# A change to a kernel

A Trainium2 kernel in raw Bass. Each change is traced through the code before it is run; then its result is given, and at the end why.

## The inputs

From the reference program:

~~~python
kernel_name = 'mk_sandwich_d1_jaxref_r8_0d89ff'
~~~

The reference program's inputs, by name, type and shape:

~~~text
L0_attn_x: float32 [16, 256, 128]
L0_attn_w_qkv: float32 [128, 384]
L0_attn_w_out: float32 [128, 128]
L0_attn_b_out: float32 [128]
L0_ffn_ln1_w: float32 [2, 128]
L0_ffn_ln1_b: float32 [2, 128]
L0_ffn_ln2_w: float32 [2, 128]
L0_ffn_ln2_b: float32 [2, 128]
L0_ffn_wq: float32 [2, 128, 128]
L0_ffn_wk: float32 [2, 128, 128]
L0_ffn_wv: float32 [2, 128, 128]
L0_ffn_wo: float32 [2, 128, 128]
L0_ffn_bq: float32 [2, 128]
L0_ffn_bk: float32 [2, 128]
L0_ffn_bv: float32 [2, 128]
L0_ffn_bo: float32 [2, 128]
L0_ffn_gate_w: float32 [2, 128, 8]
L0_ffn_gate_b: float32 [2, 8]
L0_ffn_e_w1: float32 [2, 8, 128, 512]
L0_ffn_e_b1: float32 [2, 8, 512]
L0_ffn_e_w2: float32 [2, 8, 512, 128]
L0_ffn_e_b2: float32 [2, 8, 128]
~~~

## The kernel

This version passes the check below. Parts that the changes do not touch are left out, as marked.

~~~python
from contextlib import ExitStack
import numpy as np
import concourse.bass as bass
from concourse import mybir
ALU = mybir.AluOpType
ACT = mybir.ActivationFunctionType
AX = mybir.AxisListType
F32 = mybir.dt.float32
BF16 = mybir.dt.bfloat16
I32 = mybir.dt.int32
U32 = mybir.dt.uint32
P = 128
# ... lines 13 to 16 left out
E = 8
TOP = 2
# ... lines 19 to 28 left out
def need(eng, sem, value):
    if isinstance(value, int) and value <= 0:
        return
    eng.wait_ge(sem, value)
def build(nc, x_in, w_qk, w_v, w_o, b_qk, b_v, b_o, ln1, ln2, gate_w, gate_b, e_w1, e_b1, e_w2, e_b2, out):
    B, T, D = x_in.shape
    assert D == P and T == 2 * P and B % 2 == 0 and B >= 10
    L, _, _, DFF = e_w1.shape
    FC = DFF // P
    NT = B * 2
    MAXJ = B
    JOBS = TOP * B + E
    REG = (MAXJ + 1) * T
    pe, act, dve, pool, sp = nc.tensor, nc.scalar, nc.vector, nc.gpsimd, nc.sync
    with ExitStack() as ctx:
        def sb(name, shape, dt=F32):
            return ctx.enter_context(nc.sbuf_tensor(name, shape, dt))
        def sem(name):
            return ctx.enter_context(nc.semaphore(name))
        bank = [ctx.enter_context(nc.psum_tensor(f"bank{i}", [P, 512], F32)) for i in range(8)]
        max_bank, exp_bank = bank[0:2], bank[2:4]
        pv_bank, pre_bank, mid_bank, post_bank = bank[4:8]
# ... lines 51 to 53 left out
        f_all = sb("f_all", [P, NT, P])
        hT_all = sb("hT_all", [P, NT * P])
        wqk_s = sb("wqk_s", [P, 3, 2, P])
        wv_s = sb("wv_s", [P, 3, P])
        wo_s = sb("wo_s", [P, 3, P])
        bqk_s = sb("bqk_s", [P, 3, 2])
        bv_s = sb("bv_s", [P, 3, P])
        bo_s = sb("bo_s", [P, 3, P])
        ln1_s = sb("ln1_s", [P, 3, 2])
        ln2_s = sb("ln2_s", [P, L, 2])
        gw_s = sb("gw_s", [P, L, E])
        gb_s = sb("gb_s", [P, L, E])
# ... lines 66 to 72 stand in the diff
        ones = sb("ones", [P, P])
        power = sb("power", [P, 2])
        iota_e = sb("iota_e", [P, E])
        pre_st = sb("pre_st", [P, 2, 6])
        pre_mv = sb("pre_mv", [P, 2, 2, 2])
        pre_r = sb("pre_r", [P, 2, 2])
        xn = sb("xn", [P, 2, 2, P])
        xT = sb("xT", [P, 2, T])
        qkf = sb("qkf", [P, 2, T])
# ... lines 82 to 90 left out
        oT = sb("oT", [P, 2, NG, T])
        rden = sb("rden", [P, 2, H])
        on = sb("on", [P, 2, 2, P])
        onT = sb("onT", [P, 2, T])
        att = sb("att", [P, 2, 2, P])
        post_st = sb("post_st", [P, 2, 6])
        post_mv = sb("post_mv", [P, 2, 2, 2])
        post_r = sb("post_r", [P, 2, 2])
        st2 = sb("st2", [P, 2, 6])
        mv2 = sb("mv2", [P, 2, 2, 2])
        r2 = sb("r2", [P, 2, 2])
        hn = sb("hn", [P, 2, 2, P])
# ... lines 103 to 114 stand in the diff
        b1_job = sb("b1_job", [P, TOP, FC])
        b2_all = sb("b2_all", [P, E, P])
        before = sb("before", [P, P])
        lgt = sb("lgt", [P, 2, E])
        mx = sb("mx", [P, 2, 8])
        mi = sb("mi", [P, 2, 8], U32)
        gap_all = sb("gap_all", [P, NT])
        expert_all = sb("expert_all", [P, NT, TOP])
        place_all = sb("place_all", [P, NT, TOP])
# ... lines 124 to 131 left out
        iota_j = sb("iota_j", [P, JOBS])
        earlier = sb("earlier", [P, E, E])
        tb = prob1[:, 0].rearrange("p h q -> p (h q)")
        assert max(JOBS * E, NT * TOP * E) <= HG * P
        nj, js = sb("nj", [P, E]), sb("js", [P, E])
        total = sb("total", [P, 1])
        jt = sb("jt", [P, 5, JOBS])
        job_e, job_row = sb("job_e", [P, JOBS], I32), sb("job_row", [P, JOBS], I32)
# ... lines 140 to 145 left out
        b2_job = oT[:, 1, 2].rearrange("p (i d) -> p i d", i=2)
        y_at = sb("y_at", [P, 2, 2, TOP], U32)
        y_got = sb("y_got", [P, 2, 2, TOP, P])
        weight = sb("weight", [P, 2, 2, TOP])
        x_routed = nc.dram_tensor("x_routed", [E * REG + T, P], F32, kind="Internal").ap()
        y_routed = nc.dram_tensor("y_routed", [JOBS * T, P], F32, kind="Internal").ap()
        const_ok, waited = sem("const_ok"), sem("waited")
        vconst_ok, qstack_ok = sem("vconst_ok"), sem("qstack_ok")
        x_first, x_rest = sem("x_first"), sem("x_rest")
        small_ld = sem("small_ld")
        expert_ld = [sem("expert_ld0"), sem("expert_ld1")]
        pre_stats, pre_rstd, xn_ok = sem("pre_stats"), sem("pre_rstd"), sem("xn_ok")
        xT_ps, xT_sb, qk_ps, v_ps = sem("xT_ps"), sem("xT_sb"), sem("qk_ps"), sem("v_ps")
        qkf_sb, split, v_sb = sem("qkf_sb"), sem("split"), sem("v_sb")
        stack_dma = [sem("stack_dma0"), sem("stack_dma1")]
        row_dma = [sem("row_dma0"), sem("row_dma1")]
        max_ps, max_done, negmax = sem("max_ps"), sem("max_done"), sem("negmax")
        maxT_ps, mT_sb = sem("maxT_ps"), sem("mT_sb")
        sT_ps, exp_done, sel_done, pv_ps, ot_sb = sem("sT_ps"), sem("exp_done"), sem("sel_done"), sem("pv_ps"), sem("ot_sb")
        o1_ps, attn_n, o2_ps, onT_sb, o3_ps = sem("o1_ps"), sem("attn_n"), sem("o2_ps"), sem("onT_sb"), sem("o3_ps")
        res, post_rstd = sem("res"), sem("post_rstd")
        hT_ps, hT_sb, hT_kept, lg_ps, lg_sb = sem("hT_ps"), sem("hT_sb"), sem("hT_kept"), sem("lg_ps"), sem("lg_sb")
        gate_v, gate_a, gate_p = sem("gate_v"), sem("gate_a"), sem("gate_p")
        h_ps, gelu_done, y_ps, acc = sem("h_ps"), sem("gelu_done"), sem("y_ps"), sem("acc")
        w1_got, w2_got = sem("w1_got"), sem("w2_got")
        spread_ok = sem("spread_ok")
        top, placed, rank_ps, hk_sb = sem("top"), sem("placed"), sem("rank_ps"), sem("hk_sb")
        x_sent = [sem("x_sent0"), sem("x_sent1")]
        table, pad_dma, zeros_dma = sem("table"), sem("pad_dma"), sem("zeros_dma")
        x_got = [sem("x_got0"), sem("x_got1")]
        y_sent = [sem("y_sent0"), sem("y_sent1")]
# ... lines 177 to 185 stand in the diff
            def __init__(self, v, par, phase):
                self.v, self.par, self.phase = v, par, phase
                self.b = v - phase * B
        def item(step, d):
            n, par, phase, lo, hi = step
            if isinstance(n, int):
                v = n + d
                return Item(v, v % 2, v // B) if lo <= v < hi else None
# ... lines 194 to 197 left out
        def run_steps(eng, slot, lo, hi):
# ... lines 199 to 203 left out
            for phase in range(lo // B, hi // B):
                first, last = phase * B + (6 if phase == 1 else 4), phase * B + B - 2
                peeled(at, first)
                with eng.Fori(first, last - 1, 2) as n:
# ... lines 208 to 212 left out
        def alone(eng):
            eng.sem_inc(waited, 1)
# ... lines 215 to 283 left out
        def pe_xT(i):
            pe.wait_ge(xn_ok, 2 * i.v + 2)
            need(pe, qkf_sb, 4 * i.v)
            for j in range(2):
                m = nc.tensor.transpose(pre_bank[:, j * P:(j + 1) * P], xn[:, i.par, j], ident[:])
            m.then_inc(xT_ps, 1)
        def pe_qk(i):
            pe.wait_ge(xT_sb, i.v + 1)
            if i.v - 4 >= B if isinstance(i.v, int) else i.phase > 0:
# ... lines 293 to 302 left out
        def pe_o1(i, qb):
# ... lines 304 to 308 left out
            for g in range(NG):
                m = nc.tensor.transpose(post_bank[:, g * P:(g + 1) * P], oT[:, i.par, g, qb * P:(qb + 1) * P],
                                        ident[:])
            m.then_inc(o1_ps, 1)
        def pe_o2(i):
            pe.wait_ge(attn_n, 4 * i.v + 4)
            for qb in range(2):
                m = nc.tensor.transpose(post_bank[:, qb * P:(qb + 1) * P], on[:, i.par, qb], ident[:])
# ... lines 317 to 323 left out
        def pe_hT(i):
            pe.wait_ge(res, NRES * i.v + NRES)
            end = (2 if i.v < 2 * B else 3) * B if isinstance(i.v, int) else None
            pe.wait_ge(qkf_sb, 4 * (min(i.v + 4, end) if end else i.v + 4))
            for j in range(2):
                m = nc.tensor.transpose(pre_bank[:, T + j * P:T + (j + 1) * P], hn[:, i.par, j], ident[:])
            m.then_inc(hT_ps, 1)
        def pe_logits(i):
            pe.wait_ge(hT_sb, i.v - B + 1)
            need(pe, lg_sb, i.v - B)
            for j in range(2):
                m = nc.tensor.matmul(lg_bank[:, j * E:(j + 1) * E], hT[:, i.par, j * P:(j + 1) * P],
                                     gw_s[:, 0], start=True, stop=True)
# ... lines 337 to 347 left out
        def pe_slot(step, k):
            first = item(step, -4)
            cur, nxt, nxt2, old, older, oldest = (item(step, d) for d in (0, 1, 2, -1, -2, -3))
            (ie, ge), (iv, gv), (im, gm) = group(step, k, 2), group(step, k, 3), group(step, k, 1)
            if cur:
                pe_max(cur, k, 0)
# ... lines 354 to 367 left out
            if cur:
                pe_max(cur, k, 1)
# ... lines 370 to 377 left out
            if cur:
                pe_max(cur, k, 2)
# ... lines 380 to 409 left out
        def act_oT(i, g):
# ... lines 411 to 413 left out
            nc.scalar.copy(oT[:, i.par, g], pv_bank[:, 0:T]).then_inc(ot_sb, 1)
# ... lines 415 to 422 left out
        def act_part(i):
            act.wait_ge(split, NSPLIT * i.v + 1)
            nc.scalar.copy(parts[:, i.par, :, 1], rest[:]).then_inc(split, 1)
        def act_slot(step, k):
            cur, nxt, nxt2, old, older = (item(step, d) for d in (0, 1, 2, -1, -2))
# ... lines 428 to 438 left out
            if k == 0 and older:
                act.wait_ge(o2_ps, older.v + 1)
                need(act, o3_ps, older.v - 1)
                nc.scalar.copy(onT[:, older.par], post_bank[:, 0:T]).then_inc(onT_sb, 1)
# ... lines 443 to 446 left out
            if k == 3 and older and older.phase > 0:
# ... lines 448 to 453 left out
                nc.scalar.activation(hT[:, older.par], pre_bank[:, T:2 * T], ACT.Identity,
                                     scale=ln2_s[:, older.phase - 1, 0:1], bias=ln2_s[:, older.phase - 1, 1:2])\
# ... lines 456 to 484 left out
        def dve_norm(i, qb):
# ... lines 486 to 490 left out
            nc.vector.tensor_tensor(on[:, i.par, qb].rearrange("p (h d) -> p h d", d=HD), o[:, :, 0:HD],
                                    rden[:, qb].unsqueeze(2).to_broadcast([P, H, HD]),
                                    ALU.mult).then_inc(attn_n, 1)
        def dve_stats(src, st, s, base):
            need(dve, s, base)
            alone(dve)
            for j in range(2):
                nc.vector.bn_stats(st[:, j], src[j]).then_inc(s, 1)
        def dve_moments(st, mv, s, base):
            dve.wait_ge(s, base + 2)
            alone(dve)
            for j in range(2):
                nc.vector.bn_aggr(mv[:, j], st[:, j]).then_inc(s, 1)
        def tiles(t, i):
            return [t[:, bass.ds(2 * i.b + j, 1), :].rearrange("p a d -> p (a d)") for j in range(2)]
        def pair(t, i):
            return t[:, bass.ds(2 * i.b, 2), :]
        def dve_normal(dst, src, mv, r, s, last=1):
            for j in range(2):
                nc.vector.tensor_scalar(dst[j], src[j], mv[:, j, 0:1], r[:, j:j + 1],
                                        ALU.subtract, ALU.mult).then_inc(s, last if j else 1)
        def dve_residual(i):
            base = NRES * i.v
            dve.wait_ge(o3_ps, i.v + 1)
            nc.vector.tensor_tensor(att[:, i.par], post_bank[:, 0:T].rearrange("p (j d) -> p j d", j=2),
                                    bo_s[:, i.phase:i.phase + 1].to_broadcast([P, 2, P]),
                                    ALU.add).then_inc(res, 1)
            if i.phase > 0:
                dve.wait_ge(res, base + 1)
                nc.vector.tensor_tensor(pair(f_all, i), pair(f_all, i), att[:, i.par], ALU.add).then_inc(res, 1)
        def summed(i):
            return NRES * i.v + (2 if i.phase > 0 else 1)
        def dve_residual_stats(i):
            src = tiles(f_all, i) if i.phase > 0 else [att[:, i.par, j] for j in range(2)]
# ... lines 525 to 528 left out
        def dve_normalise(i):
            dve.wait_ge(post_rstd, NRSTD * i.v + (2 if i.phase == 0 else NRSTD))
            if i.phase > 0:
# ... lines 532 to 534 left out
                dve_normal([hn[:, i.par, j] for j in range(2)], tiles(f_all, i), post_mv[:, i.par],
# ... lines 536 to 539 left out
        def dve_x(i):
            dve.wait_ge(res, NRES * i.v + 7)
            nc.vector.tensor_tensor(pair(x_all, i), pair(x_all, i), att[:, i.par], ALU.add).then_inc(res, 1)
        def dve_f(i):
            dve.wait_ge(post_rstd, NRSTD * i.v + NRSTD)
            dve_normal(tiles(f_all, i), tiles(x_all, i), mv2[:, i.par], r2[:, i.par], res)
        def dve_values(i):
            dve.wait_ge(v_ps, i.v + 1)
            need(dve, pv_ps, 4 * (i.v - 2) + 4)
            for j in range(2):
                m = nc.vector.tensor_tensor(vaug[:, i.par, j, :, 0:HD],
                                            v_bank[:, j * P:(j + 1) * P].rearrange("p (h d) -> p h d", h=H),
                                            bv_s[:, i.phase].rearrange("p (h d) -> p h d", h=H), ALU.add)
            m.then_inc(v_sb, 1)
        def dve_logits(i):
            dve.wait_ge(lg_ps, i.v - B + 1)
            need(dve, top, NTOP * (i.v - B))
            nc.vector.tensor_tensor(lgt[:], lg_bank.rearrange("p (j e) -> p j e", j=2),
                                    gb_s[:, 0:1].to_broadcast([P, 2, E]), ALU.add).then_inc(lg_sb, 1)
        def dve_top(i, piece):
            u = i.v - B
            at = NTOP * u
            if piece == 0:
                dve.wait_ge(lg_sb, u + 1)
                need(dve, top, at)
                alone(dve)
                for j in range(2):
                    nc.vector.max(out=mx[:, j], in_=lgt[:, j]).then_inc(top, 1)
            elif piece == 1:
                dve.wait_ge(top, at + 2)
                alone(dve)
                for j in range(2):
                    nc.vector.max_index(out=mi[:, j], in_max=mx[:, j], in_values=lgt[:, j]).then_inc(top, 1)
                gap = gap_all[:, bass.ds(2 * i.b, 2)]
                nc.vector.tensor_tensor(gap, mx[:, :, 1], mx[:, :, 0], ALU.subtract).then_inc(top, 1)
            else:
                dve.wait_ge(top, at + 4)
                alone(dve)
                nc.vector.tensor_copy(expert_all[:, bass.ds(2 * i.b, 2)], mi[:, :, 0:TOP]).then_inc(top, 1)
        def dve_place(i, piece):
            u = i.v - B
            at = NPLACE * u
            expert = expert_all[:, bass.ds(2 * i.b, 2)]
            place = place_all[:, bass.ds(2 * i.b, 2)]
            if piece == 0:
                dve.wait_ge(top, NTOP * u + NTOP)
                need(dve, placed, at)
                alone(dve)
                nc.vector.tensor_copy(picked[:], expert.unsqueeze(3).to_broadcast([P, 2, TOP, E]))\
                  .then_inc(spread_ok, 1)
                dve.wait_ge(spread_ok, u + 1)
                nc.vector.tensor_tensor(onehot[:].rearrange("p t r e -> p (t r) e"),
                                        picked[:].rearrange("p t r e -> p (t r) e"),
                                        iota_e[:].unsqueeze(1).to_broadcast([P, 2 * TOP, E]),
                                        ALU.is_equal).then_inc(placed, 1)
            elif piece == 1:
                dve.wait_ge(placed, at + 1)
                need(dve, rank_ps, u)
                nc.vector.tensor_tensor(either[:], onehot[:, :, 0], onehot[:, :, 1], ALU.add).then_inc(placed, 1)
            elif piece == 2:
                dve.wait_ge(rank_ps, u + 1)
                nc.vector.tensor_tensor(places[:], rank_bank.rearrange("p (t e) -> p t e", t=2),
                                        counts[:].unsqueeze(1).to_broadcast([P, 2, E]), ALU.add)\
                  .then_inc(placed, 1)
                dve.wait_ge(placed, at + 3)
                nc.vector.tensor_tensor(counts[:], sum_bank, counts[:], ALU.add).then_inc(placed, 1)
            elif piece == 3:
                dve.wait_ge(placed, at + 4)
                for t in range(2):
                    m = nc.vector.tensor_tensor(picked[:, t], onehot[:, t],
                                                places[:, t:t + 1].to_broadcast([P, TOP, E]), ALU.mult)
                m.then_inc(placed, 1)
            elif piece == 4:
                dve.wait_ge(placed, at + 5)
                nc.vector.tensor_reduce(place, picked[:], AX.X, ALU.add).then_inc(placed, 1)
            else:
                dve.wait_ge(placed, at + 6)
                need(dve, x_sent[i.par], sent(i) - 16 * 2 * TOP)
                nc.vector.scalar_tensor_tensor(out=x_at[:, i.par], in0=expert, scalar=float(REG), in1=place,
                                               op0=ALU.mult, op1=ALU.add).then_inc(placed, 1)
        def sent(i):
            return 8 * 2 * TOP * (i.v - B + (2 if i.par == 0 else 1))
        def dve_combine(i):
# ... lines 623 to 625 left out
            alone(dve)
            nc.vector.tensor_copy(weight[:, i.par], weight_all[:, bass.ds(2 * i.b, 2)]).then_inc(combined, 1)
            dve.wait_ge(combined, 5 * u + 1)
            for r in range(TOP):
                for t, f in enumerate(tiles(f_all, i)):
                    nc.vector.scalar_tensor_tensor(out=f, in0=y_got[:, i.par, t, r],
                                                   scalar=weight[:, i.par, t, r:r + 1], in1=f,
                                                   op0=ALU.mult, op1=ALU.add).then_inc(combined, 1)
# ... lines 634 to 637 left out
        def dve_mean(i):
            dve.wait_ge(hT_sb, i.v - B + 1)
            nc.vector.tensor_reduce(hmean[:, bass.ds(i.b, 1)], hT[:, i.par], AX.X, ALU.add).then_inc(lg_sb, 1)
        def dve_input(i):
            if i.phase == 0:
                dve.wait_ge(*((x_first, 16) if isinstance(i.v, int) and i.v < 4 else (x_rest, 16)))
# ... lines 644 to 647 left out
            return tiles(x_all if i.phase == 0 else f_all, i)
        def dve_slot(step, k):
            cur, nxt, nxt2, old, older, oldest, first = (item(step, d) for d in (0, 1, 2, -1, -2, -3, -4))
            im, gm = group(step, k, 1)
            ranked, placing = oldest and oldest.phase == 1, first and first.phase == 1
            if cur:
                dve_reduce(cur, k, 0)
# ... lines 655 to 660 left out
            if k == 3 and nxt2:
                dve.wait_ge(pre_rstd, 2 * nxt2.v + 2)
                need(dve, xT_ps, nxt2.v - 1)
                dve_normal([xn[:, nxt2.par, j] for j in range(2)], tiles(x_all if nxt2.phase == 0 else f_all, nxt2),
# ... lines 665 to 671 left out
            if cur:
                dve_reduce(cur, k, 1)
# ... lines 674 to 692 left out
            if cur:
                dve_reduce(cur, k, 2)
                dve_split_max(cur, k)
# ... lines 696 to 718 left out
        def pool_rstd(mv, r, s, base, last=1):
            alone(pool)
            nc.gpsimd.tensor_scalar(r, mv[:, :, 1], EPS, None, ALU.add).then_inc(s, 1)
            pool.wait_ge(s, base + 1)
            nc.gpsimd.tensor_tensor(r, r, power[:], ALU.pow).then_inc(s, last)
        def pool_select(i, g, u):
            pool.wait_ge(exp_done, unit(i, g, 2 * u))
            alone(pool)
# ... lines 727 to 729 left out
        def pool_rest(i):
# ... lines 731 to 733 left out
            alone(pool)
            nc.gpsimd.tensor_tensor(rest[:], qkf[:], parts[:, i.par, :, 0], ALU.subtract).then_inc(split, 1)
        def pool_part(i):
            pool.wait_ge(split, NSPLIT * i.v + 2)
            alone(pool)
            nc.gpsimd.tensor_tensor(parts[:, i.par, :, 2], rest[:], parts[:, i.par, :, 1],
                                    ALU.subtract).then_inc(split, 1)
        def pool_send(i):
            pool.wait_ge(placed, NPLACE * (i.v - B) + NPLACE)
            pool.wait_ge(hk_sb, i.v - B + 1)
            alone(pool)
            for t in range(2):
                for r in range(TOP):
                    nc.gpsimd.indirect_dma_start(
                        x_routed, bass.IndirectOffsetOnAxis(ap=x_at[:, i.par, t, r:r + 1], axis=0),
                        hk[:, i.par, t], None).then_inc(x_sent[i.par], 16)
        def pool_fetch(i):
            u = i.v - 2 * B
            pool.wait_ge(table, NTABLE)
            if isinstance(i.v, int) and i.b < 2:
                for par in range(2):
                    pool.wait_ge(y_sent[par], 8 * JOBS)
            need(pool, combined, 5 * (u - 1))
            need(pool, y_fetch[i.par], fetched(i) - 16 * 2 * TOP)
            alone(pool)
            nc.gpsimd.tensor_copy(y_at[:, i.par], y_at_all[:, bass.ds(2 * i.b, 2)]).then_inc(fetch_at, 1)
            pool.wait_ge(fetch_at, u + 1)
            alone(pool)
            for t in range(2):
                for r in range(TOP):
                    nc.gpsimd.indirect_dma_start(
                        y_got[:, i.par, t, r], None, y_routed,
                        bass.IndirectOffsetOnAxis(ap=y_at[:, i.par, t, r:r + 1], axis=0))\
                        .then_inc(y_fetch[i.par], 16)
        def pool_slot(step, k):
# ... lines 769 to 791 left out
            if k == 0 and oldest and oldest.phase == 2:
                pool.wait_ge(hT_sb, oldest.v - B + 1)
                nc.gpsimd.tensor_copy(hT_all[:, bass.ds(oldest.b * T, T)], hT[:, oldest.par]).then_inc(hT_kept, 1)
            if k == 3 and first and first.phase == 1:
                pool_send(first)
            if k == 3 and oldest and oldest.phase == 1:
                pool.wait_ge(res, NRES * oldest.v + NRES)
                need(pool, x_sent[oldest.par], sent(oldest) - 16 * 2 * TOP)
                alone(pool)
                nc.gpsimd.tensor_copy(hk[:, oldest.par], hn[:, oldest.par]).then_inc(hk_sb, 1)
        def sp_stack(i):
            sp.wait_ge(split, NSPLIT * i.v + NSPLIT)
            need(sp, sT_ps, 12 * (i.v - 2) + 12)
            alone(sp)
# ... lines 806 to 809 left out
        def sp_slot(step, k):
            nxt = item(step, 1)
            im, gm = group(step, k, 1)
            if im:
                sp.wait_ge(mT_sb, 4 * im.v + gm + 1)
                alone(sp)
                need(sp, sT_ps, 12 * (im.v - 2) + 3 * gm + 3)
                alone(sp)
                sp.dma_start(stack[SHIFT:P, im.par, HG * gm:HG * (gm + 1), 0],
                             mT[:, gm % 2, :]).then_inc(row_dma[gm % 2], 16)
            if k == 2 and nxt:
# ... lines 821 to 827 stand in the diff
            def step(ins):
                n[0] += 1
                ins.then_inc(table, 1)
                dve.wait_ge(table, n[0])
            def view(shape):
                size = int(np.prod(shape[1:]))
                names = "abc"[:len(shape) - 1]
                spec = "p (" + " ".join(names) + ") -> p " + " ".join(names)
# ... lines 836 to 838 left out
            step(nc.vector.tensor_copy(t, counts[:].unsqueeze(2).to_broadcast([P, E, MAXJ])))
            step(nc.vector.scalar_tensor_tensor(out=t, in0=t, scalar=1.0 / T,
                                                in1=iota_j[:, 0:MAXJ].unsqueeze(1).to_broadcast([P, E, MAXJ]),
                                                op0=ALU.mult, op1=ALU.is_gt))
            step(nc.vector.tensor_reduce(nj[:], t, AX.X, ALU.add))
            t = view([P, E, E])
            step(nc.vector.tensor_tensor(t, earlier[:], nj[:].unsqueeze(1).to_broadcast([P, E, E]), ALU.mult))
            step(nc.vector.tensor_reduce(js[:], t, AX.X, ALU.add))
            step(nc.vector.tensor_tensor(total[:], js[:, E - 1:E], nj[:, E - 1:E], ALU.add))
            t = view([P, JOBS, E])
            mask, start, row, spare, idle = (jt[:, i] for i in range(5))
            jobs_wide = iota_j[:].unsqueeze(2).to_broadcast([P, JOBS, E])
            starts = js[:].unsqueeze(1).to_broadcast([P, JOBS, E])
            step(nc.vector.tensor_tensor(t, jobs_wide, starts, ALU.is_ge))
            step(nc.vector.tensor_reduce(mask, t, AX.X, ALU.add))
            step(nc.vector.tensor_tensor(t, t, starts, ALU.mult))
            step(nc.vector.tensor_reduce(start, t, AX.X, ALU.max))
            step(nc.vector.tensor_scalar(job_e[:], mask, 1.0, None, ALU.subtract))
            step(nc.vector.tensor_tensor(row, iota_j[:], start, ALU.subtract))
            step(nc.vector.tensor_scalar(spare, mask, 1.0, float(REG), ALU.subtract, ALU.mult))
            step(nc.vector.scalar_tensor_tensor(out=row, in0=row, scalar=float(T), in1=spare, op0=ALU.mult,
                                                op1=ALU.add))
            step(nc.vector.tensor_tensor(idle, iota_j[:], total[:].to_broadcast([P, JOBS]), ALU.is_ge))
            step(nc.vector.tensor_scalar(row, row, float(E * REG), None, ALU.min))
            step(nc.vector.scalar_tensor_tensor(out=job_row[:], in0=idle, scalar=float(E * REG), in1=row,
                                                op0=ALU.mult, op1=ALU.max))
            step(nc.vector.scalar_tensor_tensor(out=pad_row[:], in0=iota_e[:], scalar=float(REG), in1=counts[:],
                                                op0=ALU.mult, op1=ALU.add))
            assert n[0] == NTABLE_JOBS
            t = view([P, NT * TOP, E])
            flat = [a[:].rearrange("p t r -> p (t r)") for a in (expert_all, place_all, y_at_all)]
            step(nc.vector.tensor_copy(t, flat[0].unsqueeze(2).to_broadcast([P, NT * TOP, E])))
            step(nc.vector.tensor_tensor(t, t, iota_e[:].unsqueeze(1).to_broadcast([P, NT * TOP, E]), ALU.is_equal))
            step(nc.vector.tensor_tensor(t, t, js[:].unsqueeze(1).to_broadcast([P, NT * TOP, E]), ALU.mult))
            step(nc.vector.tensor_reduce(flat[0], t, AX.X, ALU.add))
            step(nc.vector.scalar_tensor_tensor(out=flat[2], in0=flat[0], scalar=float(T), in1=flat[1],
                                                op0=ALU.mult, op1=ALU.add))
            dve.wait_ge(gate_a, 1)
            step(nc.vector.tensor_scalar(weight_all[:, :, 0], gap_all[:], 1.0, None, ALU.add))
            step(nc.vector.reciprocal(weight_all[:, :, 0], weight_all[:, :, 0]))
            step(nc.vector.tensor_tensor(weight_all[:, :, 1], gap_all[:], weight_all[:, :, 0], ALU.mult))
            assert n[0] == NTABLE
# ... lines 881 to 883 left out
        def dve_gate():
            n = [0]
            N = B
            dve.wait_ge(lg_sb, 2 * B)
            nc.vector.tensor_tensor(gtmp[:, 0], hmean[:].unsqueeze(2).to_broadcast([P, B, E]),
                                    gw_s[:, 1:2].to_broadcast([P, B, E]), ALU.mult).then_inc(gate_p, 1)
            dve.wait_ge(gate_p, 2)
            lg = logits[:]
            nc.vector.scalar_tensor_tensor(out=lg, in0=pre_bank[:, 0:B * E].rearrange("p (b e) -> p b e", e=E),
                                           scalar=1.0 / T, in1=gb_s[:, 1:2].to_broadcast([P, B, E]),
                                           op0=ALU.mult, op1=ALU.add).then_inc(gate_p, 1)
            dve.wait_ge(gate_p, 3)
            def step(ins):
                n[0] += 1
                ins.then_inc(gate_v, 1)
                dve.wait_ge(gate_v, n[0])
            def wide(i):
                return gsm[:, i, 0:N].unsqueeze(2).to_broadcast([P, N, E])
# ... lines 902 to 931 stand in the diff
            pe.wait_ge(gate_p, 1)
            nc.tensor.matmul(pre_bank[:, 0:B * E], ones[:], gtmp[:, 0, 0:B].rearrange("p b e -> p (b e)"),
                             start=True, stop=True).then_inc(gate_p, 1)
        def pe_hidden(j, par, rows):
            pe.wait_ge(w1_got, j + 1)
            need(pe, gelu_done, FC * (j - 1))
            for c in range(FC):
                m = nc.tensor.matmul(bank[2 * par + c // 2][:, (c % 2) * T:(c % 2 + 1) * T],
                                     w1_job[:, par, c * P:(c + 1) * P], rows, start=True, stop=True)
                if c % 2:
                    m.then_inc(h_ps, 1)
        def pe_output(j, par):
            pe.wait_ge(w2_got, j + 1)
            pe.wait_ge(gelu_done, FC * j + FC)
            need(pe, acc, 2 * (j - 1))
            for t in range(2):
                for c in range(FC):
                    m = nc.tensor.matmul(bank[4 + par][:, t * P:(t + 1) * P],
                                         hid[:, par, c, t * P:(t + 1) * P], w2_job[:, par, c],
                                         start=(c == 0), stop=(c == FC - 1))
            m.then_inc(y_ps, 1)
        def act_gelu(j, par):
            need(act, y_ps, j - 1)
            act.wait_ge(w2_got, j + 1)
            for c in range(FC):
                if c % 2 == 0:
# ... lines 958 to 974 stand in the diff
        def run_jobs(eng, body, ahead=2):
            for j in range(2):
                body(j, j)
            with eng.Fori(2, JOBS - ahead - 1, 2) as j:
                for par in range(2):
                    body(j + par, par)
            for j in range(JOBS - ahead, JOBS):
                body(j, j % 2)
        def ahead(j, d):
            return not isinstance(j, int) or j + d < JOBS
        def times(j, par):
            return 8 * (j + (2 if par == 0 else 1))
        def pe_jobs():
            def rows_T(j, par):
                pe.wait_ge(x_got[par], times(j, par))
                need(pe, xjT_sb, j - 1)
                for t in range(2):
                    m = nc.tensor.transpose(bank[6 + par][:, t * P:(t + 1) * P], xj[:, par, t], ident[:])
# ... lines 993 to 996 left out
            def body(j, par):
                if ahead(j, 2):
                    rows_T(j + 2, par)
                if ahead(j, 1):
                    hidden(j + 1, 1 - par)
                pe_output(j, par)
            pe.wait_ge(table, NTABLE_JOBS)
# ... lines 1004 to 1006 left out
            run_jobs(pe, body)
        def act_jobs():
            def rows_T(j, par):
                act.wait_ge(xjT_ps, j + 1)
                need(act, h_ps, 2 * j - 2)
                nc.scalar.activation(xjT[:, par], bank[6 + par][:, 0:T], ACT.Identity,
                                     scale=ln2_s[:, 0, 0:1], bias=ln2_s[:, 0, 1:2]).then_inc(xjT_sb, 1)
            def body(j, par):
                if ahead(j, 2):
                    rows_T(j + 2, par)
                if ahead(j, 1):
                    act_gelu(j + 1, 1 - par)
            rows_T(0, 0)
# ... lines 1020 to 1032 stand in the diff
                                        b2_job[:, par:par + 1].to_broadcast([P, 2, P]),
                                        ALU.add).then_inc(acc, 2)
                if ahead(j, 2):
# ... lines 1036 to 1049 stand in the diff
                  .then_inc(x_got[par], 16)
            def body(j, par):
                if ahead(j, 4):
                    load(j + 4, par)
                sp.wait_ge(acc, 2 * j + 2)
                alone(sp)
                at = bass.ds(j * T, T)
                sp.dma_start(y_routed[at].rearrange("(t p) d -> p t d", p=P), yj[:, par]).then_inc(y_sent[par], 16)
            sp.wait_ge(table, NTABLE_JOBS)
            for e in range(E):
                row = nc.sync.value_load(pad_row[0:1, e:e + 1], min_val=0, max_val=E * REG - T)
                sp.dma_start(x_routed[bass.ds(row, T)].rearrange("(t p) d -> p t d", p=P), zeros[:])\
                  .then_inc(pad_dma, 16)
            sp.wait_ge(pad_dma, 16 * E)
            sp.wait_ge(zeros_dma, 16)
            for par in range(2):
                sp.wait_ge(x_sent[par], 8 * 2 * TOP * B)
            for j in range(4):
                load(j, j % 2)
            run_jobs(sp, body, 4)
        def pe_experts():
            def rows(b):
                return hT_all[:, bass.ds(b * T, T)]
# ... lines 1073 to 1141 stand in the diff
        def _(_):
            sp.dma_start(x_all[:, 0:8], x_dram[:, 0:8]).then_inc(x_first, 16)
            for t, d in ((wqk_s, w_qk), (bqk_s, b_qk), (ln1_s, ln1), (wv_s, w_v), (wo_s, w_o)):
                sp.dma_start(t[:], d).then_inc(small_ld, 16)
            sp.dma_start(x_all[:, 8:NT], x_dram[:, 8:NT]).then_inc(x_rest, 16)
            sp.wait_ge(qstack_ok, 1)
            sp.wait_ge(vconst_ok, 6)
            sp.dma_start(x_routed[E * REG:E * REG + T].rearrange("(t p) d -> p t d", p=P), zeros[:])\
              .then_inc(zeros_dma, 16)
# ... lines 1151 to 1153 left out
            with sp.Fori(0, B) as b:
                sp.wait_ge(fin_x, b + 1)
                alone(sp)
                sp.dma_start(out_dram[:, bass.ds(2 * b, 2), :], x_all[:, bass.ds(2 * b, 2), :]).then_inc(out_dma, 16)
            sp.wait_ge(out_dma, 16 * B)
        @block.gpsimd
        def _(_):
            nc.gpsimd.memset(stack[:, :, :, 0], 0.0).then_inc(qstack_ok, 1)
            nc.gpsimd.memset(ident[:], 0.0).then_inc(const_ok, 1)
# ... lines 1163 to 1166 left out
            nc.gpsimd.iota(iota_j[:], pattern=[[1, JOBS]], base=0, channel_multiplier=0,
# ... lines 1168 to 1171 left out
            nc.gpsimd.affine_select(out=before[:], in_=before[:], compare_op=ALU.is_gt, fill=0.0, base=0,
                                    pattern=[[1, P]], channel_multiplier=-1).then_inc(const_ok, 1)
            nc.gpsimd.affine_select(out=earlier[:], in_=earlier[:], compare_op=ALU.is_gt, fill=0.0, base=0,
                                    pattern=[[1, E], [-1, E]], channel_multiplier=0).then_inc(const_ok, 1)
            nc.gpsimd.affine_select(out=ident[:], in_=ident[:], compare_op=ALU.not_equal, fill=1.0, base=0,
                                    pattern=[[-1, P]], channel_multiplier=1).then_inc(const_ok, 1)
            nc.gpsimd.affine_select(out=maskneg[:], in_=maskneg[:], compare_op=ALU.is_ge, fill=MASKED, base=0,
                                    pattern=[[0, HG], [-1, P]], channel_multiplier=1).then_inc(const_ok, 1)
# ... lines 1180 to 1186 stand in the diff
                    pool_rstd(mv2[:, par], r2[:, par], fin_p, 2 * (n + par))
        @block.scalar
# ... lines 1189 to 1195 stand in the diff
                act.dma_start(w1_s[:], e_w1[l].rearrange("e d f -> d e f")).then_inc(expert_ld[l], 16)
                act.dma_start(w2_s[:].rearrange("p e c d -> p (e c) d"),
                              e_w2[l].rearrange("e (c p) d -> p (e c) d", p=P)).then_inc(expert_ld[l], 16)
            load_experts(0)
            run_steps(act, act_slot, *RUNS[0])
            act_gap()
            act_jobs()
# ... lines 1203 to 1208 stand in the diff
        @block.vector
        def _(_):
            nc.vector.memset(stack[:, :, :, 1], 1.0).then_inc(vconst_ok, 1)
            nc.vector.memset(vaug[:], 0.0).then_inc(vconst_ok, 1)
            dve.wait_ge(vconst_ok, 2)
            nc.vector.memset(vaug[:, :, :, :, HD:HD + 1], 1.0).then_inc(vconst_ok, 1)
            nc.vector.memset(ones[:], 1.0).then_inc(vconst_ok, 1)
            nc.vector.memset(zeros[:], 0.0).then_inc(vconst_ok, 1)
            nc.vector.memset(counts[:], 0.0).then_inc(vconst_ok, 1)
            dve.wait_ge(small_ld, SMALL)
            dve.wait_ge(const_ok, 12)
            run_steps(dve, dve_slot, *RUNS[0])
            dve_tables()
            dve_jobs()
# ... lines 1223 to 1229 stand in the diff
                    dve_stats(tiles(f_all, i), st2, fin_v, 4 * i.v)
                    dve_moments(st2, mv2[:, par], fin_v, 4 * i.v)
                for par in range(2):
                    i = Item(n + par, par, 0)
                    dve.wait_ge(fin_p, 2 * i.v + 2)
                    dve_normal([hn[:, par, j] for j in range(2)], tiles(f_all, i), mv2[:, par], r2[:, par], fin_n)
                    dve.wait_ge(fin_n, 2 * i.v + 2)
                    nc.vector.tensor_tensor(pair(x_all, i), pair(x_all, i), hn[:, par], ALU.add).then_inc(fin_x, 1)
            with dve.Fori(0, B - 1, 2) as n:
                final(n)
        @block.tensor
        def _(_):
            pe.wait_ge(const_ok, 12)
            pe.wait_ge(vconst_ok, 6)
            pe.wait_ge(small_ld, SMALL)
# ... lines 1245 to 1249 left out
def kernel(**inputs):
# ... lines 1251 to 1266 left out
    arrays = {
# ... lines 1268 to 1276 left out
        "ln2": np.stack([columns([w, b]) for w, b in zip(f["ln2_w"], f["ln2_b"])], 1),
        "gate_w": f["gate_w"].transpose(1, 0, 2),
        "gate_b": f["gate_b"],
        "e_w1": f["e_w1"],
        "e_b1": f["e_b1"].reshape(2, E, -1, P).transpose(3, 0, 1, 2),
        "e_w2": f["e_w2"],
        "e_b2": f["e_b2"].transpose(1, 0, 2),
# ... lines 1284 to 1292 left out
~~~

## The check

Each version is built for the chip and then run in the instruction-level simulator with its race detector on. The run must end, and the outputs must be finite and agree with the reference within bounds. A version can fail by a data race, a semaphore race, a deadlock, NaN or inf, wrong values, a read of memory that it has not written, or a refusal by the build. The simulator fills memory that was never written with NaN and refuses most reads of bytes that still belong to an earlier tile. The race detector takes semaphore waits and drains, with what follows from them, as order. Queue order serves between TensorE's matmuls and transposes, except in the row-tile case below; on another engine it does not order a compute instruction's write after an earlier compute instruction's read, whatever the distance. It also counts as data races, when nothing orders them, two engines on one PSUM bank and 32-partition quadrant, reads included; two matmuls from different row tiles of one tiling mode into one bank and quadrant; and two Pool instructions in which different Q7 cores both read or both write the same 16 partitions, the cores being counted from each operand's start partition. A wait on an engine's compute instruction covers its earlier compute instructions. Most reads of SBUF or PSUM bytes last written under another tensor's name are refused, padding included.

## Change 1, to the kernel above

~~~diff
--- before.py
+++ after.py
@@ -66,7 +66,6 @@
         w1_s = sb("w1_s", [P, E, DFF])
         w2_s = sb("w2_s", [P, E, FC, P])
         b1_s = sb("b1_s", [P, L, E, FC])
-        b2_s = sb("b2_s", [E, L, P])
         ident = sb("ident", [P, P])
         identb = sb("identb", [P, P], BF16)
         maskneg = sb("maskneg", [P, HG, P], BF16)
@@ -103,12 +102,9 @@
         hT = sb("hT", [P, 2, T])
         logits = sb("logits", [P, B, E])
         hmean = sb("hmean", [P, B])
-        gtmp = sb("gtmp", [P, 5, B, E])
+        gtmp = sb("gtmp", [P, 4, B, E])
         gsm = sb("gsm", [P, 7, B])
-        cw = sb("cw", [P, B, E])
         hid = prob0
-        cwt = sb("cwt", [P, 2, E])
-        cwT = sb("cwT", [E, P])
         chosen = sb("chosen", [P, TOP, B], I32)
         w1_job = sb("w1_job", [P, TOP, DFF])
         w2_job = sb("w2_job", [P, TOP, FC, P])
@@ -177,9 +173,9 @@
         xjT_ps, xjT_sb, yj_sb = sem("xjT_ps"), sem("xjT_sb"), sem("yj_sb")
         fetch_at, combined = sem("fetch_at"), sem("combined")
         y_fetch = [sem("y_fetch0"), sem("y_fetch1")]
-        cw_copied, cwT_ps, cwT_sb, b2_ps, b2_add = sem("cw_copied"), sem("cwT_ps"), sem("cwT_sb"), sem("b2_ps"), sem("b2_add")
+        bias_ld, bias_add = sem("bias_ld"), sem("bias_add")
         fin_v, fin_p, fin_n, fin_x, out_dma = sem("fin_v"), sem("fin_p"), sem("fin_n"), sem("fin_x"), sem("out_dma")
-        SMALL = 13 * 16
+        SMALL = 12 * 16
         x_dram = x_in.rearrange("b (j p) d -> p (b j) d", p=P)
         out_dram = out.rearrange("b (j p) d -> p (b j) d", p=P)
         class Item:
@@ -821,7 +817,7 @@
                 sp_stack(nxt)
         block = ctx.enter_context(nc.Block())
         RUNS = [(0, 2 * B), (2 * B, 3 * B)]
-        G0 = 19
+        CHOSEN, G0 = 12, 15
         NTABLE_JOBS, NTABLE = 18, 26
         def dve_tables():
             n = [0]
@@ -902,30 +898,27 @@
             iota = iota_e[:].unsqueeze(1).to_broadcast([P, N, E])
             cur = lg
             for r in range(2):
-                t, oh = gtmp[:, 1, 0:N], gtmp[:, 2 + r, 0:N]
+                t, oh = gtmp[:, 1, 0:N], gtmp[:, 2, 0:N]
                 step(nc.vector.tensor_reduce(gsm[:, r, 0:N], cur, AX.X, ALU.max))
                 step(nc.vector.tensor_tensor(t, cur, wide(r), ALU.is_equal))
                 step(nc.vector.scalar_tensor_tensor(out=t, in0=t, scalar=-100.0, in1=iota, op0=ALU.mult,
                                                     op1=ALU.add))
                 step(nc.vector.tensor_reduce(gsm[:, 2 + r, 0:N], t, AX.X, ALU.min))
-                step(nc.vector.tensor_tensor(oh, t, wide(2 + r), ALU.is_equal))
                 if r == 0:
-                    step(nc.vector.scalar_tensor_tensor(out=gtmp[:, 4, 0:N], in0=oh, scalar=-3e38, in1=lg,
+                    step(nc.vector.tensor_tensor(oh, t, wide(2 + r), ALU.is_equal))
+                    step(nc.vector.scalar_tensor_tensor(out=gtmp[:, 3, 0:N], in0=oh, scalar=-3e38, in1=lg,
                                                         op0=ALU.mult, op1=ALU.add))
-                    cur = gtmp[:, 4, 0:N]
+                    cur = gtmp[:, 3, 0:N]
             step(nc.vector.tensor_tensor(gsm[:, 4, 0:N], gsm[:, 1, 0:N], gsm[:, 0, 0:N], ALU.subtract))
+            step(nc.vector.tensor_scalar(chosen[:], gsm[:, 2:4, 0:N], 100.0, None, ALU.add))
+            assert n[0] == CHOSEN
             dve.wait_ge(gate_a, 2)
             step(nc.vector.tensor_scalar(gsm[:, 6, 0:N], gsm[:, 5, 0:N], 1.0, None, ALU.add))
             step(nc.vector.reciprocal(gsm[:, 6, 0:N], gsm[:, 6, 0:N]))
             step(nc.vector.tensor_tensor(gsm[:, 5, 0:N], gsm[:, 5, 0:N], gsm[:, 6, 0:N], ALU.mult))
-            step(nc.vector.tensor_scalar(chosen[:], gsm[:, 2:4, 0:N], 100.0, None, ALU.add))
-            step(nc.vector.tensor_tensor(gtmp[:, 2, 0:N], gtmp[:, 2, 0:N], wide(6), ALU.mult))
-            step(nc.vector.tensor_tensor(gtmp[:, 3, 0:N], gtmp[:, 3, 0:N], wide(5), ALU.mult))
-            nc.vector.tensor_tensor(cw[:, 0:N], gtmp[:, 2, 0:N], gtmp[:, 3, 0:N], ALU.add)\
-              .then_inc(gate_v, G0 - n[0])
-            dve.wait_ge(gate_v, G0)
+            assert n[0] == G0
         def act_gate():
-            act.wait_ge(gate_v, 12)
+            act.wait_ge(gate_v, CHOSEN - 1)
             N = B
             nc.scalar.activation(gsm[:, 5, 0:N], gsm[:, 4, 0:N], ACT.Exp).then_inc(gate_a, 1)
         def pe_gate():
@@ -958,17 +951,18 @@
                     act.wait_ge(h_ps, 2 * j + c // 2 + 1)
                 nc.scalar.activation(hid[:, par, c], bank[2 * par + c // 2][:, (c % 2) * T:(c % 2 + 1) * T],
                                      ACT.Gelu, bias=b1_job[:, par, c:c + 1]).then_inc(gelu_done, 1)
-        def dve_w1(j, par, e):
-            need(dve, h_ps, 2 * j - 2)
-            alone(dve)
-            nc.vector.tensor_copy(w1_job[:, par:par + 1], w1_s[:, bass.ds(e, 1)]).then_inc(w1_got, 1)
+        def pool_w1(j, par, table_entry):
+            e = nc.gpsimd.value_load(table_entry, min_val=0, max_val=E - 1)
+            need(pool, h_ps, 2 * j - 2)
+            alone(pool)
+            nc.gpsimd.tensor_copy(w1_job[:, par:par + 1], w1_s[:, bass.ds(e, 1)]).then_inc(w1_got, 1)
         def dve_w2(layer, j, par, e):
             need(dve, y_ps, j - 1)
+            need(dve, acc if layer == 0 else bias_add,
+                 2 * j - 2 if layer == 0 else j - 1 - JOBS)
             alone(dve)
             nc.vector.tensor_copy(w2_job[:, par:par + 1], w2_s[:, bass.ds(e, 1)])
-            if layer == 0:
-                need(dve, acc, 2 * j - 2)
-                nc.vector.tensor_copy(b2_job[:, par:par + 1], b2_all[:, bass.ds(e, 1)])
+            nc.vector.tensor_copy(b2_job[:, par:par + 1], b2_all[:, bass.ds(e, 1)])
             nc.vector.tensor_copy(b1_job[:, par:par + 1], b1_s[:, layer, bass.ds(e, 1)]).then_inc(w2_got, 1)
         def expert_of(table_entry):
             return nc.vector.value_load(table_entry, min_val=0, max_val=E - 1)
@@ -1020,13 +1014,21 @@
             rows_T(1, 1)
             act_gelu(0, 0)
             run_jobs(act, body)
-        def dve_jobs():
-            def entry(j):
-                return job_e[0:1, bass.ds(j, 1)] if not isinstance(j, int) else job_e[0:1, j:j + 1]
+        def entry(table, j):
+            return table[0:1, j:j + 1] if isinstance(j, int) else table[0:1, bass.ds(j, 1)]
+        def pool_jobs():
             def body(j, par):
                 if ahead(j, 2):
-                    e = expert_of(entry(j + 2))
-                    dve_w1(j + 2, par, e)
+                    pool_w1(j + 2, par, entry(job_e, j + 2))
+            pool.wait_ge(expert_ld[0], 32)
+            pool.wait_ge(table, NTABLE_JOBS)
+            for j in range(2):
+                pool_w1(j, j, entry(job_e, j))
+            run_jobs(pool, body)
+        def dve_jobs():
+            def body(j, par):
+                if ahead(j, 2):
+                    e = expert_of(entry(job_e, j + 2))
                 dve.wait_ge(y_ps, j + 1)
                 need(dve, y_sent[par], times(j, par) - 16)
                 nc.vector.tensor_tensor(yj[:, par], bank[4 + par][:, 0:T].rearrange("p (t d) -> p t d", t=2),
@@ -1036,14 +1038,12 @@
                     dve_w2(0, j + 2, par, e)
             dve.wait_ge(expert_ld[0], 32)
             for j in range(2):
-                e = expert_of(entry(j))
-                dve_w1(j, j, e)
+                e = expert_of(entry(job_e, j))
                 dve_w2(0, j, j, e)
             run_jobs(dve, body)
         def sp_jobs():
             def load(j, par):
-                entry = job_row[0:1, bass.ds(j, 1)] if not isinstance(j, int) else job_row[0:1, j:j + 1]
-                row = nc.sync.value_load(entry, min_val=0, max_val=E * REG)
+                row = nc.sync.value_load(entry(job_row, j), min_val=0, max_val=E * REG)
                 need(sp, xjT_ps, j - 1)
                 alone(sp)
                 sp.dma_start(xj[:, par], x_routed[bass.ds(row, T)].rearrange("(t p) d -> p t d", p=P))\
@@ -1073,69 +1073,52 @@
             def body(b, last):
                 j = JOBS + TOP * b
                 pe_hidden(j + 1, 1, rows(b))
-                pe.wait_ge(cw_copied, b + 1)
-                nc.tensor.transpose(bank[6][0:E, 0:P], cwt[:, 0], ident[:]).then_inc(cwT_ps, 1)
                 pe_output(j, 0)
                 if not last:
                     pe_hidden(j + 2, 0, rows(b + 1))
-                pe.wait_ge(cwT_sb, b + 1)
-                need(pe, b2_add, b)
-                nc.tensor.matmul(bank[7][:, 0:P], cwT[:], b2_s[:, 1], start=True, stop=True).then_inc(b2_ps, 1)
                 pe_output(j + 1, 1)
             pe.wait_ge(hT_kept, B)
-            pe.wait_ge(gate_v, G0)
+            pe.wait_ge(gate_v, CHOSEN)
             pe_hidden(JOBS, 0, rows(0))
-            body(0, False)
-            with pe.Fori(1, B - 1) as b:
+            with pe.Fori(0, B - 1) as b:
                 body(b, False)
             body(B - 1, True)
         def act_experts():
-            def body(b):
-                j = JOBS + TOP * b
-                act_gelu(j, 0)
-                act.wait_ge(cwT_ps, b + 1)
-                need(act, b2_ps, b)
-                nc.scalar.copy(cwT[:], bank[6][0:E, 0:P]).then_inc(cwT_sb, 1)
-                act_gelu(j + 1, 1)
-            body(0)
-            with act.Fori(1, B) as b:
-                body(b)
+            with act.Fori(0, B) as b:
+                for r in range(TOP):
+                    act_gelu(JOBS + TOP * b + r, r)
+        def pool_experts():
+            pool.wait_ge(gate_v, CHOSEN)
+            pool.wait_ge(expert_ld[1], 32)
+            with pool.Fori(0, B) as b:
+                for r in range(TOP):
+                    pool_w1(JOBS + TOP * b + r, r, chosen[0:1, r, bass.ds(b, 1)])
         def dve_experts():
             def body(b, last):
-                need(dve, cwT_ps, b)
-                need(dve, acc, 2 * (JOBS + TOP * b))
-                alone(dve)
-                nc.vector.tensor_copy(cwt[:, 0], cw[:, bass.ds(b, 1), :].rearrange("p a e -> p (a e)"))
-                for r in range(TOP):
-                    m = nc.vector.tensor_copy(cwt[:, 1, r:r + 1], gsm[:, 6 - r, bass.ds(b, 1)])
-                m.then_inc(cw_copied, 1)
-                dve.wait_ge(cw_copied, b + 1)
                 for r in range(TOP):
                     j = JOBS + TOP * b + r
+                    weight = gsm[:, 6 - r, bass.ds(b, 1)]
                     if not last:
                         e = expert_of(chosen[0:1, r, bass.ds(b + 1, 1)])
-                        dve_w1(j + 2, r, e)
+                    need(dve, acc, 2 * j)
+                    pairs = f_all[:, bass.ds(2 * b, 2), :]
+                    nc.vector.scalar_tensor_tensor(out=pairs, in0=b2_job[:, r:r + 1].to_broadcast([P, 2, P]),
+                                                   scalar=weight, in1=pairs,
+                                                   op0=ALU.mult, op1=ALU.add).then_inc(bias_add, 1)
+                    dve.wait_ge(bias_add, j - JOBS + 1)
                     dve.wait_ge(y_ps, j + 1)
-                    need(dve, acc, 2 * j)
                     for t in range(2):
                         f = f_all[:, bass.ds(2 * b + t, 1), :].rearrange("p a d -> p (a d)")
                         nc.vector.scalar_tensor_tensor(out=f, in0=bank[4 + r][:, t * P:(t + 1) * P],
-                                                       scalar=cwt[:, 1, r:r + 1], in1=f,
+                                                       scalar=weight, in1=f,
                                                        op0=ALU.mult, op1=ALU.add).then_inc(acc, 1)
                     if not last:
                         dve_w2(1, j + 2, r, e)
-                dve.wait_ge(b2_ps, b + 1)
-                dve.wait_ge(acc, 2 * j + 2)
-                nc.vector.tensor_tensor(f_all[:, bass.ds(2 * b, 2), :], f_all[:, bass.ds(2 * b, 2), :],
-                                        bank[7][:, 0:P].unsqueeze(1).to_broadcast([P, 2, P]),
-                                        ALU.add).then_inc(b2_add, 1)
+            dve.wait_ge(bias_ld, 16)
             dve.wait_ge(expert_ld[1], 32)
             for r in range(TOP):
-                e = expert_of(chosen[0:1, r, 0:1])
-                dve_w1(JOBS + r, r, e)
-                dve_w2(1, JOBS + r, r, e)
-            body(0, False)
-            with dve.Fori(1, B - 1) as b:
+                dve_w2(1, JOBS + r, r, expert_of(chosen[0:1, r, 0:1]))
+            with dve.Fori(0, B - 1) as b:
                 body(b, False)
             body(B - 1, True)
         @block.sync
@@ -1180,7 +1163,9 @@
             pool.wait_ge(const_ok, 11)
             nc.gpsimd.tensor_copy(identb[:], ident[:]).then_inc(const_ok, 1)
             run_steps(pool, pool_slot, *RUNS[0])
+            pool_jobs()
             run_steps(pool, pool_slot, *RUNS[1])
+            pool_experts()
             with pool.Fori(0, B - 1, 2) as n:
                 for par in range(2):
                     pool.wait_ge(fin_v, 4 * (n + par) + 4)
@@ -1189,7 +1174,7 @@
         def _(_):
             for t, d in ((bv_s, b_v), (bo_s, b_o), (gb_s, gate_b), (b2_all, e_b2[:, 0])):
                 act.dma_start(t[:], d.partition_broadcast(P)).then_inc(small_ld, 16)
-            for t, d in ((ln2_s, ln2), (gw_s, gate_w), (b1_s, e_b1), (b2_s, e_b2)):
+            for t, d in ((ln2_s, ln2), (gw_s, gate_w), (b1_s, e_b1)):
                 act.dma_start(t[:], d).then_inc(small_ld, 16)
             act.wait_ge(small_ld, SMALL)
             def load_experts(l):
@@ -1203,6 +1188,7 @@
             act.wait_ge(w1_got, JOBS)
             act.wait_ge(w2_got, JOBS)
             load_experts(1)
+            act.dma_start(b2_all[:], e_b2[:, 1].partition_broadcast(P)).then_inc(bias_ld, 16)
             run_steps(act, act_slot, *RUNS[1])
             act_gate()
             act_experts()
@@ -1223,7 +1209,7 @@
             run_steps(dve, dve_slot, *RUNS[1])
             dve_gate()
             dve_experts()
-            dve.wait_ge(b2_add, B)
+            dve.wait_ge(acc, 2 * (JOBS + TOP * B))
             def final(n):
                 for par in range(2):
                     i = Item(n + par, par, 0)
~~~

### Trace

1. The hunks, in order.
- `b2_s` is dropped; `gtmp` goes from 5 to 4 planes; `cw`, `cwt` and `cwT` are dropped.
- Five `cw*`/`b2_*` semaphores become `bias_ld` and `bias_add`; `SMALL` is 12*16.
- `CHOSEN, G0 = 12, 15`, and `dve_gate` is reordered; `act_gate` waits `CHOSEN - 1`.
- `dve_w1` becomes `pool_w1`; `dve_w2` copies `b2_job` for both layers, guarded by `acc` or `bias_add`.
- `entry` is hoisted; `pool_jobs` is new; `dve_jobs` loses its w1 copy.
- `pe_experts` loses the cw transpose and bias matmul (banks 6 and 7) and waits for `CHOSEN`; `pool_experts` is new.
- `dve_experts` adds the bias from `b2_job` with scalar `gsm[:, 6 - r, ds(b)]`.
- ACT reloads `b2_all` for layer 1; the final DVE wait moves to `acc`.

2. Is `SMALL` right? SP issues 5 loads, ACT 4 broadcasts and 3 plain loads. That is 12, as the constant says.

3. Gate counts. For r=0 there are reduce 1, equal 2, stt 3, min 4, `oh` 5 and stt 6; for r=1, counts 7 to 10. The subtract is 11, `chosen` is 12, then 13, 14 and 15. Both asserts hold. ACT reads `gsm[:, 4]` after 11, the subtract. `dve.wait_ge(gate_a, 2)` precedes the read of `gsm[:, 5]`; `dve_tables` already expects one earlier `gate_a` increment. The planes of `gtmp` used are 0 to 3, so the index fits. `chosen` still comes from min(t)+100.

4. Pool's w1 copy: is the WAR on `w1_job` closed? `pe_hidden` gives two `h_ps` increments per job (FC=4, as the `bank[2 * par + c // 2]` layout implies). Job j overwrites job j-2's slot, and `need(pool, h_ps, 2 * j - 2)` covers hidden j-2. At j=JOBS the value is 2*JOBS-2 and JOBS = 2B+8 is even, so parity continues. The RAW by PE is covered by `w1_got` at j+1. `job_e` is read after `pool.wait_ge(table, NTABLE_JOBS)`, and `chosen` after `gate_v` 12. `w1_s` is reloaded only after `act.wait_ge(w1_got, JOBS)`, which now counts Pool's copies.

5. Does Pool deadlock between its runs? `pool_jobs` waits for the table, the expert load and `h_ps`. PE body j issues hidden j+1 before output j; w1 of j+1 needs hidden j-1. It advances, and Pool then enters RUNS[1], where `pool_fetch` wants `y_sent`, produced without further work of Pool. No cycle shows.

6. `b2_all` reload: DVE's layer 0 reads come before the `w2_got` increment of the third copy. ACT waits `w2_got` at JOBS first, and a wait covers earlier instructions. DVE's new reads follow `dve.wait_ge(bias_ld, 16)`. Closed.

7. `b2_job` is `oT[:, 1, 2]`, written by ACT and read by PE in RUNS[1]. In layer 1 DVE writes it only after `dve_gate`. `dve.wait_ge(lg_sb, 2 * B)` rests on the means from hT, which follow the o1 transposes through the attention chain. The name is the same tensor's. The layer 0 reads of `b2_job` are covered through `acc`, `y_sent` and the fetch.

8. PE's weaker gate wait: does anything lose its cover between 12 and 15? Bank 5's logits read ends before `dve.wait_ge(gate_p, 3)`. ACT's hT read of bank 5 is covered by `hT_sb`, then `hT_kept` at B. Banks 6 and 7 are no longer used by the experts.

9. The WAR on `b2_job` in layer 1: `dve_w2(1, j+2)` needs `bias_add` at j+1-JOBS. For j=JOBS that is 1, the count that job JOBS's bias add gives. `w2_job` and `b1_job` rest on `y_ps`, as before.

10. The RAW on `b2_job` in layer 1: what orders the bias add after the copy? In layer 0 the add follows `dve.wait_ge(y_ps, j + 1)`, and `pe_output` waits `w2_got` at j+1, so the chain closes. In layer 1 the bias add stands before the `y_ps` wait. Its only wait is `need(dve, acc, 2 * j)`.
- Middle trip, j=JOBS+4: `acc` at 2j means job j-1's two accumulations are done. `dve_w2(1, j)` was issued after job j-2's and before job j-1's, so the wait covers the copy.
- j=JOBS+1: `acc` at 2*JOBS+2 comes from job JOBS's accumulations, issued after both prologue `dve_w2` calls. Covered.
- First trip, j=JOBS: `acc` at 2*JOBS was reached by the last layer 0 job, long before the prologue copy into `b2_job[:, 0]`. It covers nothing of that copy.

11. Does another wait lie between the prologue and that first add? The sequence is `dve_w2(1, JOBS, 0)`, a value load, `dve_w2(1, JOBS+1, 1)`, the Fori, a value load of `chosen`, then the add. `dve_w2(1, JOBS+1)` waits `y_ps` at JOBS, a layer 0 value; its `bias_add` need is 0 and is skipped. `alone(dve)` increments `waited` and waits for nothing. No wait on `w2_got` stands on DVE. Four copies lie between. The Trainium skill's VectorE page says the pipeline drain does not make a same-engine read-after-write safe, although its measured case is cured by one intervening op. The check counts only waits and explicit drains, and none is printed. Whether `value_load` drains is not shown.

12. The other operands of the first add: `gsm` planes 5 and 6 are behind `gate_v` 15, and `f_all` is behind the same DVE waits. The next accumulation waits `bias_add` at j-JOBS+1, so `f_all` is ordered. `weight` is a `[P, 1]` scalar at a register offset, where the earlier code copied into `cwt` first. The skill does not say that this is refused.

13. Values: bias times weight per expert equals the former combined matmul, and `final` starts after all `acc`. Arithmetic agrees.

14. The forecast: the one open pair is the prologue's copy into `b2_job[:, 0]` against the first layer 1 bias add, on every schedule. A data race report is expected. The doubt is whether queue distance or the value load counts as order; a refusal of the dynamic scalar is a lesser risk.

Verdict before the run: it fails with a data race (chance of passing: 36 in 100).

### Result

The version failed with a data race.

~~~text
RaceCondition: Single-core race (core 0)
READ(oT) without proper synchronization with prior op WRITE(oT) which is DVE instruction #2771, but this READ is only synchronized with DVE instructions through #2769.
Prior Instruction I-10189 : DVE TensorCopy out=[dt.float32@oT_set+1536:[[2048, 128], [1, 128]]] in=[dt.float32@b2_all_set:R[DVE_tmp_10194][[1024, 128], [1, 128]]] 
Current Instruction I-10272 : DVE TensorScalarPtr out=[dt.float32@f_all_set:R[DVE_tmp_10270][[4096, 128], [1, 256]]] in=[dt.float32@oT_set+1536:[[2048, 128], [0, 2], [1, 128]], dt.float32@gsm_set:R[DVE_tmp_10277][[112, 128], [1, 1]], dt.float32@f_all_set:R[DVE_tmp_10270][[4096, 128], [1, 256]]] op0=AluOpType.mult reverse0=False op1=AluOpType.add reverse1=False apply_transpose=False is_tensor_scalar_addr=False is_scalar_tensor_tensor=True is_tensor_tensor_scan=False negate_second_output=False  update:S[bias_add]++1
~~~

## Trying a fix

Step 10 found this fault. DVE #2771 is the prologue's copy into `b2_job[:, 0]`, at `oT` offset 1536; the reader is the first layer 1 bias add, synchronized only through #2769. A repair can wait for the prologue's `w2_got`; later trips already have `acc`.

~~~diff
--- before.py
+++ after.py
@@ -1119,4 +1119,5 @@
             for r in range(TOP):
                 dve_w2(1, JOBS + r, r, expert_of(chosen[0:1, r, 0:1]))
+            dve.wait_ge(w2_got, JOBS + TOP)
             with dve.Fori(0, B - 1) as b:
                 body(b, False)
~~~

The `w2_got` count stands at JOBS after layer 0 and gains one per prologue call, so JOBS + TOP is reached before the loop and covers both slots' copies. All those increments are already issued, so the wait cannot deadlock, and later ones are ordered after it. From job JOBS+2 on, `acc` at 2 * j covers the copy. The remaining risk is a fault that the first one hid, such as one in Pool's layer 1 copies. Chance of passing: 85 in 100.

The patched version passed the check.

The run confirms that `dve.wait_ge(w2_got, JOBS + TOP)` cures the fault; the patched version was not run on a chip. For the first add, JOBS + 1 would be enough, so the line also makes that add wait for slot 1's copies. That possible overlap is given up, and the rest of the change stays. No other printed place needs the same mend.

## Why change 1 failed

By the check's rule, DVE issue order does not order a write before a later DVE read; only waits and drains do. Before the change, `b2_job` served layer 0 alone, behind the `y_ps` wait. On a chip, harm looks unlikely but was not run: four copies lie between, and the Trainium skill's VectorE page has one intervening operation as enough in its cases, though the drain alone is not.

The trace in hindsight. The forecast of the trace was right. Step 10 decided it, by taking j=JOBS separately from JOBS+1 and JOBS+4, and step 11 found no other wait between copy and add that covers the copy; both hold. The first result settles two doubts: neither queue distance nor `value_load` ordered the pair for the checker, and the build accepted the `gsm` scalar at a register offset. Steps 5 and 7 lean partly on left-out lines for Pool's progress and the attention chain; the patched version bears both out in the simulator only. It also showed no second fault behind the first.

To carry over. When an operation moves ahead of the wait that used to follow a producer's chain, recheck its reads on the first trip after a prologue: a counter carried over from the previous phase may already hold the waited value.
